# A change to a kernel

A Trainium2 kernel in raw Bass. Each change is traced through the code before it is run; then its result is given, and at the end why.

## The inputs

From the reference program:

~~~python
kernel_name = 'mk_vit_tower_cls_d1_tok_img256_r4_bac19c'
~~~

The reference program's inputs, by name, type and shape:

~~~text
x: float32 [8, 64, 128, 64]
cls_tok: float32 [1, 1, 64]
L0_tok_W: float32 [64, 1152]
L0_attn_WQ: float32 [64, 64]
L0_attn_WK: float32 [64, 64]
L0_attn_WV: float32 [64, 64]
L0_ffn_Wr: float32 [64, 8]
L0_ffn_br: float32 [8]
L0_ffn_W1: float32 [8, 64, 64]
L0_ffn_b1: float32 [8, 64]
L0_ffn_g1: float32 [8, 64]
L0_ffn_be1: float32 [8, 64]
L0_ffn_m1: float32 [8, 64]
L0_ffn_v1: float32 [8, 64]
L0_ffn_W2: float32 [8, 64, 64]
L0_ffn_b2: float32 [8, 64]
L0_ffn_g2: float32 [8, 64]
L0_ffn_be2: float32 [8, 64]
L0_ffn_m2: float32 [8, 64]
L0_ffn_v2: float32 [8, 64]
L0_ffn_Wo: float32 [8, 64, 64]
L0_ffn_bo: float32 [8, 64]
~~~

## The kernel

This version passes the check below. Parts that the changes do not touch are left out, as marked.

~~~python
from contextlib import ExitStack
import numpy as np
import concourse.bass as bass
from concourse import mybir
F32 = mybir.dt.float32
F32R = mybir.dt.float32r
ALU = mybir.AluOpType
ACT = mybir.ActivationFunctionType
AX = mybir.AxisListType.X
NB, C, T, V = 8, 64, 128, 64
D = 64
NTOK = 16
PATCH = 16
STEP = 8
S = V * NTOK
# ... lines 16 to 20 left out
NEXP, NPAIR = 8, 4
CH = 512
QG = 4
SCALE = 1.0 / np.sqrt(D)
# ... lines 25 to 36 left out
def tower(nc, x, cls_tok, tok_W, WQ, WK, WV, Wr, br, W1, b1, g1, be1, m1, v1,
# ... lines 38 to 45 left out
    with ctx:
# ... lines 47 to 49 left out
        WB = XW[:, 0:4096].rearrange("p (e s) -> p e s", e=NEXP)
# ... lines 51 to 58 left out
        bo2 = sb("bo2", [64, 2, D])
# ... lines 60 to 71 left out
        E2T = sb("E2T", [128, NB, CH])
        h1 = [h_.rearrange("p (c a s) -> p c a s", c=2, a=NPAIR)
              for h_ in (sb("h1", [128, 2 * NPAIR * CH])[:, :], X1[:, :])]
# ... lines 75 to 91 left out
        W1f = sb("W1f", [128, NEXP * D])
        W2f = sb("W2f", [128, NPAIR, D])
        Wof = sb("Wof", [128, NEXP, D])
        c2sel = sb("c2sel", [64, NEXP * 24])
        negc2 = sb("negc2", [128, NEXP])
        WrB = sb("WrB", [128, 2 * NEXP])
        brB = sb("brB", [128, NEXP])
# ... lines 99 to 102 left out
        s1, c1 = bn_s[:, 0, :], bn_c[:, 0, :]
# ... lines 104 to 114 left out
        gl9 = sb("gl9", [128, 9, NEXP])
        gw9 = sb("gw9", [128, 9, NEXP])
# ... lines 117 to 124 left out
        t2c = sb("t2c", [64, NEXP, 8])
# ... lines 126 to 134 left out
        wTc = EPs[0:NEXP, CH:CH + 128]
        e2tok = e232[:, :, :].rearrange("p (i c) d -> p c i d", c=2)
        O32 = [xc[:, QG * i:QG * i + QG, :] for i in range(2)]
        t2 = [[PT[1][:, e, :] for e in range(NEXP)],
              [(EPs[:, CH * e:CH * e + CH] if e < 4 else t2b[:, e - 4, :]) for e in range(NEXP)]]
# ... lines 140 to 142 left out
        MM = pb("MM", [128, 2 * CH])
        M0, M1 = MM[:, 0:CH], MM[:, CH:2 * CH]
        L1p = [[Sp[i][:, CH * c:CH * c + CH] for c in range(2)] for i in range(2)]
        L2p = [[PTp[0][:, :], PTp[1][:, :]], L1p[0]]
        yP = [[M0, M1], L1p[1]]
        Q0, Q1 = L1p[1]
        ld_first, ld_w0, ld_w, ld_ffn, ld_bn, st_cls = (
            sem(n) for n in "ld_first ld_w0 ld_w ld_ffn ld_bn st_cls".split())
# ... lines 151 to 154 left out
        y_ready, z_done, zt_ready, h_done = (
            sem(n) for n in "y_ready z_done zt_ready h_done".split())
# ... lines 157 to 167 left out
        a0_done, ot_done, pv_done, pvs_done, h2_done = (
            sem(n) for n in "a0_done ot_done pv_done pvs_done h2_done".split())
# ... lines 170 to 175 left out
        l1_ready, h1_done, l2_ready, t_done = (
            sem(n) for n in "l1_ready h1_done l2_ready t_done".split())
# ... lines 178 to 180 left out
        st_half = [sem(f"st_half{c}") for c in range(2)]
        once = {
            "pool_steps": """const_set const_set const_set const_set ag_z gwp_z bo_z wr_z u0_z pick_made pick_made c_var c_rstd bn_var bn_m bn_rstd bn_scale bn_ms bn_shift
                bn_c2z bn_diag bn_w2
                k_h1 k_h2 t_pvs k_var k_rstd t_varA t_rstdA t_varB t_rstdB c_t""".split(),
            "act_steps": """c_sq a_copied a_copied a_copied a_copied bn_Tc c_e0Tc
# ... lines 187 to 196 stand in the diff
        def nth(step, n):
            engine, = (steps for steps in once.values() if step in steps)
            return [0, *(place + 1 for place, name in enumerate(engine) if name == step)][max(n, 0)]
        def up_to_last(batches):
            return min(batches, NB) if isinstance(batches, int) else batches
        def at(value):
# ... lines 203 to 222 left out
        def _(sp):
# ... lines 224 to 241 left out
            for half in range(2):
                sp.dma_start(W1f[64 * half:64 * half + 64, :].rearrange("p (e h) -> p e h", e=NEXP),
                               W1.rearrange("e d h -> d e h")).then_inc(ld_ffn, 16)
            for half in range(2):
                sp.dma_start(W2f[64 * half:64 * half + 64, :, :],
                               W2.rearrange("(a s) h k -> s h a k", s=2)[half, :, :, :]).then_inc(ld_ffn, 16)
            for half in range(2):
                sp.dma_start(Wof[64 * half:64 * half + 64, :, :], Wo.rearrange("e h k -> h e k")).then_inc(ld_ffn, 16)
            sp.wait_ge(pool_steps, nth("wr_z", 1))
            for c in range(2):
                sp.dma_start(WrB[64 * c:64 * c + 64, NEXP * c:NEXP * c + NEXP], Wr).then_inc(ld_ffn, 16)
            for c in range(2):
                sp.dma_start(bo2[NEXP * c:NEXP * c + NEXP, c, :], bo).then_inc(ld_ffn, 16)
            sp.dma_start(brB[:, :], br.rearrange("(a e) -> a e", a=1).to_broadcast([128, NEXP])).then_inc(ld_ffn, 16)
            with sp.Fori(1, NB // 2) as j:
# ... lines 257 to 264 left out
            with sp.Fori(0, NB) as b:
# ... lines 266 to 271 left out
        def _(pool):
# ... lines 273 to 279 left out
            pool.memset(bo2[:, :, :], 0.0).then_inc(pool_steps, 1)
# ... lines 281 to 288 left out
            for r in range(2):
                rows = slice(64 * r, 64 * r + 64)
                pool.tensor_copy(pick[rows, :, :, :], eye2[rows, 0:2 * NEXP].rearrange("p (c a s) -> p a c s", c=2, s=2)[:, :, :, r]
# ... lines 292 to 294 left out
            pool.tensor_scalar(st[:, 2, 0:1], st[:, 1, 0:1], 1.0 / D, EPS_LN, ALU.mult, ALU.add).then_inc(pool_steps, 1)
# ... lines 296 to 299 left out
            pool.tensor_scalar(bn[:, 1, :, :], bn[:, 1, :, :], 1.0, EPS_BN, ALU.mult, ALU.add).then_inc(pool_steps, 1)
# ... lines 301 to 309 left out
            pool.tensor_tensor(bn_c[:, :, :], bn[:, 2, :, :], bn[:, 4, :, :], ALU.add).then_inc(pool_steps, 1)
            pool.wait_ge(pool_steps, nth("bn_shift", 1))
            pool.memset(c2sel[:, :], 0.0).then_inc(pool_steps, 1)
# ... lines 313 to 315 left out
            def ln1_rstd(b):
                pool.wait_ge(n1_ss, at(b + 1))
                pool.sem_inc(passed_pool)
                pool.tensor_scalar(st[:, 2, :], st[:, 1, :], 1.0 / D, EPS_LN, ALU.mult, ALU.add).then_inc(n1_var, 1)
# ... lines 320 to 328 left out
            def add_rest(b, g):
# ... lines 330 to 335 left out
                pool.tensor_tensor(hb, hb, pv[:, :, :], ALU.add).then_inc(pvs_done, 1)
# ... lines 337 to 340 left out
                pool.tensor_tensor(hb, hb, ot[:, :, :], ALU.add).then_inc(h2_done, 1)
            def ln2_rstd(b):
                pool.wait_ge(n2_ss, at(b + 1))
                pool.sem_inc(passed_pool)
                pool.tensor_scalar(st2[:, 2, :], st2[:, 1, :], 1.0 / D, EPS_LN, ALU.mult, ALU.add).then_inc(n2_var, 1)
# ... lines 346 to 348 left out
            def feat_sum(b):
# ... lines 350 to 353 left out
                pool.tensor_tensor(facc[:, :, :], facc[:, :, :], E2T[:, bass.ds(b, 1), :], ALU.add).then_inc(facc_done, 1)
# ... lines 355 to 357 left out
            pool.wait_ge(ld_ffn, 16 * 11)
# ... lines 359 to 361 left out
            def body(b, q, first=False, last=False):
                late, end = 1 if first else 0, 1 if last else 0
                for t in range(NT):
                    if t < NT - 1:
                        tri(b, t + 1)
                    elif not last:
                        tri(b + 1, 0)
                    if not first:
                        if t == 2 + end:
                            add_rest(b - 1, 1)
                        if t == 5:
                            ln2_rstd(b - 1)
                        if t == 7 and not last:
                            feat_sum(b - 1)
                    if not last:
                        if t == 1 + late:
                            ln1_rstd(b + 1)
                    if t == 6 + late:
                        add_rest(b, 0)
                    if t == 4 and last:
                        class_h()
            def class_h():
                pool.wait_ge(dve_steps, nth("k_a0", 1))
                pool.tensor_tensor(ccx[:, :], v0B[0:8, :], clsS[:, 6:7].to_broadcast([8, D]), ALU.mult).then_inc(pool_steps, 1)
                pool.wait_ge(pool_steps, nth("k_h1", 1))
                pool.tensor_tensor(h2c[:, :], ccx[:, :], c0B[0:8, :], ALU.add).then_inc(pool_steps, 1)
            def class_rstd():
                pool.wait_ge(dve_steps, nth("k_ss", 1))
                pool.tensor_scalar(clsS[:, 10:11], clsS[:, 9:10], 1.0 / D, EPS_LN, ALU.mult, ALU.add).then_inc(pool_steps, 1)
                pool.wait_ge(pool_steps, nth("k_var", 1))
                pool.tensor_tensor(clsS[:, 11:12], clsS[:, 10:11], cst[0:8, 8:9], ALU.pow).then_inc(pool_steps, 1)
            body(0, 0, first=True)
            with pool.Fori(0, NB // 2 - 1) as j:
                body(2 * j + 1, 1)
                body(2 * j + 2, 0)
            body(NB - 1, 1, last=True)
# ... lines 398 to 401 left out
            pool.tensor_tensor(last, last, pv[:, :, :], ALU.add).then_inc(pool_steps, 1)
            class_rstd()
            for name, half in (("A", slice(0, QG)), ("B", slice(QG, NT))):
                pool.wait_ge(dve_steps, nth("t_ss" + name, 1))
                pool.tensor_scalar(st2[:, 2, half], st2[:, 1, half], 1.0 / D, EPS_LN, ALU.mult, ALU.add).then_inc(pool_steps, 1)
                pool.wait_ge(pool_steps, nth("t_var" + name, 1))
                pool.tensor_tensor(st2[:, 3, half], st2[:, 2, half], cst[:, 8:8 + QG], ALU.pow).then_inc(pool_steps, 1)
            def resid(b, c):
                hb = Hb(b, QG * c, QG)
                pool.tensor_tensor(hb, hb, wob[:, QG * c:QG * c + QG, :], ALU.add).then_inc(hw_done, 1)
# ... lines 412 to 415 left out
            pool.tensor_tensor(h2c[:, :], h2c[:, :], wob[0:8, NT, :], ALU.add).then_inc(hw_done, 1)
            with pool.Fori(0, NB) as b:
# ... lines 418 to 420 left out
        def _(act):
# ... lines 422 to 434 left out
            act.wait_ge(pe_steps, nth("a_ready", 1))
            for i in range(2):
                copy(A32[:, i, :], M1[:, 0:D]).then_inc(act_steps, 1)
            copy(AT32[:, :], M1[0:64, D:2 * D]).then_inc(act_steps, 1)
            copy(WVT[:, :], M1[:, 2 * D:3 * D]).then_inc(act_steps, 1)
            def z_copy(b):
                act.wait_ge(y_ready, at(b + 1))
                act.wait_ge(zt_ready, at(b))
                copy(Zv, M0[:, :].rearrange("p (n v) -> p v n", n=NTOK)).then_inc(z_done, 1)
            def h_copy(b):
                act.wait_ge(zt_ready, at(b + 1))
                copy(Hb(b).rearrange("p (c i) d -> p c i d", c=2), M0[:, :].rearrange("p (i c d) -> p c i d", c=2, d=D))\
                    .then_inc(h_done, 1)
# ... lines 448 to 450 left out
            def et_copy(b, q):
                act.wait_ge(et_ready, at(b + 1))
                copy(eT[q][:, :], M1[:, :]).then_inc(et_done, 1)
# ... lines 454 to 457 left out
            def g_copy(b, q, first=False):
                act.wait_ge(g_ready, at(b + 1))
                if first:
                    copy(G[q][:, 0:CH], M1[:, :]).then_inc(g0_done, 1)
                copy(G[q][:, CH:S], PTp[0][:, :]).then_inc(g1_done, 1)
                if not first:
                    copy(G[q][:, 0:CH], M1[:, :]).then_inc(g0_done, 1)
            def expo(b, q, t):
# ... lines 466 to 468 left out
                act.activation(EP[:, t % 2, n:n + 128], Sp[t % 2][:, n:n + 128], ACT.Exp, bias=negm[q][:, t:t + 1],
                               scale=SCALE).then_inc(exp_done, 1)
                if t > 0:
                    act.activation(EP[:, t % 2, 0:n], Sp[t % 2][:, 0:n], ACT.Exp, bias=negm[q][:, t:t + 1],
                                   scale=SCALE).then_inc(left_done, 1)
# ... lines 474 to 481 left out
            def u_copy(b, g):
                act.wait_ge(u_ready, at(2 * b + g + 1))
                act.wait_ge(o_ready, at(2 * b + g - 1))
                if g == 0:
                    act.wait_ge(pool_steps, nth("u0_z", 1))
                    copy(U2[0][0:64, :], M1[0:64, :]).then_inc(u_done, 1)
                    copy(U2[0][64:128, 128:CH], M1[64:128, 128:CH]).then_inc(u_done, 1)
                else:
                    copy(U2[1][:, :], M1[:, :]).then_inc(u_done, 1)
            def class_exp(b, g):
                act.wait_ge(p0_arg, at(2 * b + g + 1))
                act.activation(pz[:, 1, :], pz[:, 0, :], ACT.Exp).then_inc(p0_exp, 1)
            def ln2_sq(b):
                act.wait_ge(n2_cent, at(b + 1))
                act.wait_ge(e2t_ready, at(b))
                act.activation(e232[:, :, :], xc2[:, :, :], ACT.Square).then_inc(n2_sq, 1)
# ... lines 498 to 506 stand in the diff
            h_copy(0)
            act.wait_ge(pe_steps, nth("c_e0T", 1))
            copy(e0T[:, :], M1[0:64, 3 * D:3 * D + 128]).then_inc(act_steps, 1)
            ln1_sq(0, 0)
            act.wait_ge(pe_steps, nth("bn_rows", 1))
            copy(s2B, Q0[:, 0:NPAIR * D]).then_inc(act_steps, 1)
            act.wait_ge(pool_steps, nth("bn_c2z", 1))
            for s, c2 in enumerate((Q0[:, 256:260], Q1[:, 256:260])):
                act.activation(negc2[:, s:NEXP:2], c2, ACT.Copy, scale=-1.0).then_inc(act_steps, 1)
            for s, c2 in enumerate((Q0[0:64, 256:260], Q1[0:64, 256:260])):
                copy(c2sel[:, 25 * s + 8::50], c2).then_inc(act_steps, 1)
            et_copy(0, 0)
            g_copy(0, 0, first=True)
            act.wait_ge(pe_steps, nth("c_vec", 1))
# ... lines 521 to 528 left out
            def body(b, q, first=False, last=False, y_next=True):
                late, end = 1 if first else 0, 1 if last else 0
                for t in range(NT):
                    if t > 0:
                        pt_copy(b, t - 1)
                    elif not first:
# ... lines 535 to 541 left out
                    if t == 7 and y_next:
# ... lines 543 to 547 left out
                    if t == 7 and y_next:
                        h_copy(b + 2)
                    if t == 0 and first:
                        h_copy(1)
                    if t == late and not last:
                        ln1_sq(b + 1, 1 - q)
                    if not first:
# ... lines 555 to 566 stand in the diff
                        if t == 7 and last:
                            class_exp(b, 1)
                            e2t_copy(b - 1, M0)
                        elif t == 7:
                            e2t_copy(b - 1, M1)
                    if t == 5:
# ... lines 573 to 578 stand in the diff
            def h1_half(b, p, c):
                act.wait_ge(l1_ready, at(8 * b + 2 * p + c + 1))
                act.wait_ge(l2_ready, at(8 * (b - 1) + 2 * p - 6))
                act.activation(h1[b % 2][:, c, p, :], L1p[p % 2][c], ACT.Relu, bias=c1[:, p:p + 1],
                               scale=s1[:, p:p + 1]).then_inc(h1_done, 1)
            def h1_pair(b, p):
                h1_half(b, p, 0)
                h1_half(b, p, 1)
            body(0, 0, first=True)
            with act.Fori(0, NB // 2 - 2) as j:
                body(2 * j + 1, 1)
                body(2 * j + 2, 0)
            body(NB - 3, 1)
            body(NB - 2, 0, y_next=False)
            body(NB - 1, 1, last=True, y_next=False)
            b = NB - 1
            def last_sq(name, half):
                act.wait_ge(dve_steps, nth("t_cent" + name, 1))
                act.activation(sq[:, half, :], xc2[:, half, :], ACT.Square).then_inc(act_steps, 1)
            act.wait_ge(pe_steps, nth("t_u46", 1))
            act.wait_ge(o_ready, 2 * NB - 2)
            copy(UT[:, 0:3 * 128], M1[:, 0:3 * 128]).then_inc(act_steps, 1)
            pt_copy(b, NT - 1)
# ... lines 602 to 624 stand in the diff
            def y_copy(b, c):
# ... lines 626 to 636 stand in the diff
                for n in range(6 + 4 * b, min(10 + 4 * b, NPAIR * NB)):
                    h1_pair(n // NPAIR, n % NPAIR)
            y_copy(NB - 1, 0)
            y_copy(NB - 1, 1)
        @block.vector
        def _(dve):
            dve.wait_ge(ld_first, 32)
            dve.tensor_tensor(eye2[:, :], ident[:, 0:D], ident[:, D:2 * D], ALU.add).then_inc(eye2_done, 1)
# ... lines 645 to 653 left out
            dve.tensor_scalar(c1B[:, :], c0B[:, :], st[:, 0, 0:1], None, ALU.add).then_inc(dve_steps, 1)
# ... lines 655 to 657 left out
            dve.tensor_tensor(Wef[:, 0:4, 0, :], sumE[:, 0:4, :], sumO[:, 0:4, :], ALU.add).then_inc(dve_steps, 1)
# ... lines 659 to 664 left out
            def ln1_centre(b):
                dve.wait_ge(h_done, at(b + 1))
# ... lines 667 to 671 left out
                dve.tensor_tensor(xc[:, :, :], Hb(b), bc(st[:, 0, :], D), ALU.add).then_inc(n1_cent, 1)
# ... lines 673 to 700 left out
            def class_arg(b, q, g):
                ts = slice(QG * g, QG * g + QG)
                dve.wait_ge(negm_done, at(8 * b + 4 * g + 4))
                dve.scalar_tensor_tensor(out=pz[:, 0, :], in0=sr[q][:, g:NT:2, 0], scalar=SCALE, in1=negm[q][:, ts],
                                         op0=ALU.mult, op1=ALU.add).then_inc(p0_arg, 1)
            def p0_rest(b, q, g):
# ... lines 707 to 712 left out
                dve.scalar_tensor_tensor(out=pz[:, 3, :], in0=rsum[q][:, ts], scalar=EPS_SUM, in1=pz[:, 2, :],
                                         op0=ALU.add, op1=ALU.add).then_inc(tot_done, 1)
# ... lines 715 to 719 left out
            def o_norm(b, g):
                dve.wait_ge(o_ready, at(2 * b + g + 1))
                dve.wait_ge(h2_done, at(2 * b + g))
                dve.tensor_tensor(ot[:, :, :], M1[:, 0:QG * D].rearrange("p (t d) -> p t d", d=D), bc(pz[:, 3, :], D),
                                  ALU.mult).then_inc(ot_done, 1)
            def ln2_centre(b):
# ... lines 726 to 731 left out
                dve.tensor_tensor(xc2[:, :, :], Hb(b), bc(st2[:, 0, :], D), ALU.add).then_inc(n2_cent, 1)
# ... lines 733 to 745 left out
            def class_max():
                dve.wait_ge(pe_steps, nth("k_r0T", 1))
                dve.reduce_max(clsS[:, 0:1], M0[0:8, 0:128], AX).then_inc(dve_steps, 1)
                dve.wait_ge(dve_steps, nth("k_max", 1))
                dve.tensor_scalar(clsS[:, 1:2], clsS[:, 0:1], w00[0:8, 0:1], -SCALE, ALU.max, ALU.mult).then_inc(dve_steps, 1)
                dve.wait_ge(dve_steps, nth("k_max2", 1))
                dve.scalar_tensor_tensor(out=clsS[:, 2:3], in0=w00[0:8, 0:1], scalar=SCALE, in1=clsS[:, 1:2],
                                         op0=ALU.mult, op1=ALU.add).then_inc(dve_steps, 1)
            def class_weight():
# ... lines 755 to 757 left out
                dve.wait_ge(dve_steps, nth("k_p0", 1))
                dve.tensor_scalar(clsS[:, 5:6], clsS[:, 4:5], EPS_SUM, None, ALU.add).then_inc(dve_steps, 1)
                dve.wait_ge(dve_steps, nth("k_tot", 1))
                dve.reciprocal(clsS[:, 5:6], clsS[:, 5:6]).then_inc(dve_steps, 1)
                dve.wait_ge(dve_steps, nth("k_rc", 1))
                dve.tensor_tensor(clsS[:, 6:7], clsS[:, 4:5], clsS[:, 5:6], ALU.mult).then_inc(dve_steps, 1)
            def class_centre():
                dve.wait_ge(pool_steps, nth("k_h2", 1))
                dve.reduce_sum(clsS[:, 7:8], h2c[:, :], AX).then_inc(dve_steps, 1)
                dve.wait_ge(dve_steps, nth("k_sum", 1))
                dve.tensor_scalar(clsS[:, 8:9], clsS[:, 7:8], -1.0 / D, None, ALU.mult).then_inc(dve_steps, 1)
                dve.wait_ge(dve_steps, nth("k_mean", 1))
                dve.tensor_scalar(ccx[:, :], h2c[:, :], clsS[:, 8:9], None, ALU.add).then_inc(dve_steps, 1)
# ... lines 771 to 777 stand in the diff
                        smax(b, q, t + 1)
# ... lines 779 to 788 stand in the diff
                        if t == late:
                            ln1_centre(b + 1)
                        if t == 1 + late:
                            ln1_ss(b + 1, 1 - q)
                        if t == 2 + late:
# ... lines 794 to 796 left out
                    if not first:
# ... lines 798 to 801 left out
                        if t == 2 + end:
                            o_norm(b - 1, 1)
                        if t == 3 + end:
                            ln2_centre(b - 1)
                        if t == 5 and not last:
                            ln2_ss(b - 1)
                    if t == 4:
                        class_arg(b, q, 0)
                    if t == 5:
# ... lines 811 to 816 stand in the diff
                        if t == 2:
                            class_max()
                        if t == 4:
                            class_weight()
                        if t == 5:
                            class_centre()
                            ln2_ss(b - 1)
                        if t == 6:
                            class_ss()
            body(0, 0, first=True)
            dve.wait_ge(act_steps, nth("c_vecc", 2))
            dve.wait_ge(dve_steps, nth("c_e0", 1))
# ... lines 829 to 838 stand in the diff
                dve.tensor_scalar(st2[:, 0, half], st2[:, 0, half], -1.0 / D, None, ALU.mult).then_inc(dve_steps, 1)
                dve.wait_ge(dve_steps, nth("t_mean" + name, 1))
                dve.tensor_tensor(xc2[:, half, :], Hb(b, half.start, QG), bc(st2[:, 0, half], D), ALU.add).then_inc(dve_steps, 1)
            def last_ss(name, half):
                dve.wait_ge(act_steps, nth("t_sq" + name, 1))
                dve.reduce_sum(st2[:, 1, half], sq[:, half, :], AX).then_inc(dve_steps, 1)
            def last_add(t, o):
                dve.scalar_tensor_tensor(out=H[:, b, D * t:D * t + D], in0=o, scalar=pz[:, 3, t - QG:t - QG + 1],
                                         in1=H[:, b, D * t:D * t + D], op0=ALU.mult, op1=ALU.add,
# ... lines 848 to 857 left out
            dve.wait_ge(pe_steps, nth("t_o46", 1))
            for t in range(QG, NT - 1):
                last_add(t, M1[:, D * (t - QG):D * (t - QG) + D])
# ... lines 861 to 863 left out
            dve.wait_ge(pe_steps, nth("t_o7", 1))
            last_add(NT - 1, M0[:, 128:128 + D])
# ... lines 866 to 870 left out
            dve.tensor_tensor(facc[:, 0, :], facc[:, 0, :], E2T[:, b - 1, :], ALU.add).then_inc(facc_done, 1)
            dve.wait_ge(e2t_ready, NB - 1)
            last_e(0, A).then_inc(dve_steps, 1)
            dve.wait_ge(pe_steps, nth("c_l1", 1))
            dve.tensor_tensor(h1c[:, :, :], PTp[1][:, 352:384].rearrange("p (a n) -> p a n", n=8), bc(s1, 8), ALU.mult).then_inc(dve_steps, 1)
            dve.wait_ge(dve_steps, nth("c_hs", 1))
            dve.tensor_tensor(h1c[:, :, :], h1c[:, :, :], bc(c1, 8), ALU.add).then_inc(dve_steps, 1)
# ... lines 878 to 880 left out
            dve.wait_ge(pe_steps, nth("q_lf", 1))
            dve.scalar_tensor_tensor(out=gl9[:, :, :], in0=M0[:, 0:72].rearrange("p (t e) -> p t e", e=NEXP), scalar=1.0 / NB,
                                     in1=bct(brB[:, :], 9), op0=ALU.mult, op1=ALU.add).then_inc(dve_steps, 1)
            dve.wait_ge(pe_steps, nth("c_l2", 1))
            for s in range(2):
                dve.tensor_tensor(t2c[:, s:NEXP:2, :], (PTp[s][0:64, 0:32]).rearrange("p (a n) -> p a n", n=8),
                                  bc(negc2[0:64, s:NEXP:2], 8), ALU.max).then_inc(dve_steps, 1)
            dve.wait_ge(pe_steps, nth("q_lg", 1))
            dve.wait_ge(dve_steps, nth("q_lga", 1))
            dve.scalar_tensor_tensor(out=gl9[:, 0:NT, :], in0=M0[:, 0:64].rearrange("p (t e) -> p t e", e=NEXP),
                                     scalar=1.0 / NB, in1=gl9[:, 0:NT, :], op0=ALU.mult, op1=ALU.add).then_inc(dve_steps, 1)
# ... lines 892 to 894 left out
            dve.tensor_tensor(gl9[:, :, :], gl9[:, :, :], bc(gs9[:, 0, :], NEXP), ALU.subtract).then_inc(dve_steps, 1)
# ... lines 896 to 900 left out
            for r in range(2):
                dve.tensor_tensor(gwp[:, :, r, 0:2 * NEXP].rearrange("p i (c e) -> p i c e", c=2),
                                  gl9[:, 0:NT, :].rearrange("p (i c) e -> p i c e", c=2),
                                  gs9[:, 2, 0:NT].rearrange("p (i c) -> p i c", c=2).unsqueeze(3).to_broadcast([128, QG, 2, NEXP]),
                                  ALU.mult).then_inc(dve_steps, 1)
            dve.tensor_tensor(gw9[:, NT:NT + 1, :], gl9[:, NT:NT + 1, :], bc(gs9[:, 2, NT:NT + 1], NEXP), ALU.mult).then_inc(dve_steps, 1)
            dve.wait_ge(pe_steps, nth("q_wT", 1))
            dve.tensor_copy(wT[:, 256:CH], M1[:, 0:256]).then_inc(dve_steps, 1)
# ... lines 909 to 915 left out
            def out_add(b, c):
# ... lines 917 to 920 left out
                dve.tensor_tensor(O32[c][:, :, :], y[:, :, 0, :], Hb(b, QG * c, QG), ALU.add).then_inc(oa_done, 1)
                dve.wait_ge(oa_done, at(2 * b + c + 1))
                dve.tensor_tensor(O32[c][:, :, :], y[:, :, 1, :], O32[c][:, :, :], ALU.add).then_inc(o_done, 1)
            dve.wait_ge(pe_steps, nth("q_wb", 1))
            dve.tensor_copy(wob[:, 0:NT, :].rearrange("p (c i) d -> p i c d", c=2), M0[:, :].rearrange("p (i c d) -> p i c d", c=2, d=D))
            dve.tensor_copy(wob[:, NT, :], M1[:, 0:D]).then_inc(dve_steps, 1)
            for p in range(NPAIR):
                dve.wait_ge(act_steps, nth("q_bcc", p + 1))
# ... lines 929 to 931 left out
            dve.tensor_tensor(Oc[:, :], M1[0:8, 192:192 + D], h2c[:, :], ALU.add).then_inc(oc_done, 1)
# ... lines 933 to 945 left out
        def _(pe):
            ON = dict(start=True, stop=True)
# ... lines 948 to 968 left out
            def y_part(b, n, j0):
                if n == 0 and j0 == 0:
                    pe.wait_ge(ld_xa[b], 32)
                    pe.wait_ge(h_done, at(b))
                if n == 0 and j0 == 8:
                    pe.wait_ge(ld_x[b], 32)
                for c in range(2):
                    vs = slice(32 * c, 32 * c + 32)
                    rows = slice(64 * c, 64 * c + 64)
                    if n < 4:
                        pe.matmul(M0[rows, 32 * j0:32 * j0 + 256], Wef[:, n, 0, :], X[b][:, j0:j0 + 8, n, vs],
                                  start=(n == 0), stop=False, skip_group_check=True)
                    else:
                        j1 = min(j0 + 9, 16)
                        pe.matmul(M0[rows, 32 * j0:32 * (j1 - 1)], Wef[:, n - 4, 1, :], X[b][:, j0 + 1:j1, n - 4, vs],
# ... lines 984 to 986 left out
            def y_pad(q):
                for c in range(2):
                    ins = pe.matmul(M0[64 * c:64 * c + 64, CH - 32:CH], Wef[64:128, 4, 1, :], X[q][64:128, 15, 3, 32 * c:32 * c + 32],
                                    start=False, stop=True, skip_group_check=True)
                return ins
            def y_piece(b, q, n):
                if n == 0:
                    pe.wait_ge(ld_x[q], at(16 * b + 32 - 16 * q))
                    pe.wait_ge(h_done, at(b))
                for c in range(2):
                    vs = slice(32 * c, 32 * c + 32)
                    if n < 4:
                        pe.matmul(M0[64 * c:64 * c + 64, :], Wef[:, n, 0, :], X[q][:, :, n, vs],
                                  start=(n == 0), stop=False, skip_group_check=True)
                    else:
                        pe.matmul(M0[64 * c:64 * c + 64, 0:CH - 32], Wef[:, n - 4, 1, :], X[q][:, 1:16, n - 4, vs],
# ... lines 1003 to 1005 left out
            def z_turn(b):
                pe.wait_ge(z_done, at(b + 1))
                for i in range(QG):
                    ins = pe.transpose(M0[:, 128 * i:128 * i + 128], Z[:, 128 * i:128 * i + 128], ident[:, :])
                ins.then_inc(zt_ready, 1)
            def e_turn(b, q):
                pe.wait_ge(e_done, at(b + 1))
                pe.wait_ge(ot_done, at(2 * (b - 1)))
                for i in range(QG):
                    ins = pe.transpose(M1[:, 128 * i:128 * i + 128], e32[q][:, 2 * i:2 * i + 2, :], ident[:, :])
                ins.then_inc(et_ready, 1)
            def g_pair(b, q, late=0):
                pe.wait_ge(et_done, at(b + 1))
                pe.wait_ge(pt_done, at(NCH * (b - 1) + 3 + 2 * late))
                for c in range(2):
                    rows = slice(64 * c, 64 * c + 64)
                    ins = pe.matmul((M1, PTp[0])[c][:, :], A32[rows, :, :], eT[q][rows, :], **ON)
                ins.then_inc(g_ready, 1)
            def sr_turn(b, q, late=0):
                pe.wait_ge(pt_done, at(NCH * (b - 1) + 4 + 2 * late))
                for i in range(QG):
                    ins = pe.matmul(PTp[1][:, 384 + 4 * i:388 + 4 * i], eT[q][:, 128 * i:128 * i + 128], agT[:, :], **ON)
                ins.then_inc(sr_ready, 1)
            def score(b, q, t):
# ... lines 1030 to 1035 left out
                for s in range(2):
                    for c in range(2):
                        rows = slice(64 * c, 64 * c + 64)
                        ins = pe.matmul(Sp[t % 2][64 * s:64 * s + 64, CH * c:CH * c + CH],
                                        G[q][rows, 128 * t + 64 * s:128 * t + 64 * s + 64], eT[q][rows, :], **ON)
# ... lines 1041 to 1055 left out
            def u_last(first, last, bank, c0):
                for k in range(QG + last + 1):
                    lo, hi = 128 * max(first, k - QG), 128 * last + 128
                    top = D if k % 4 in (1, 2) else 0
                    ins = pe.matmul(bank[top:top + D, c0 + lo - 128 * first:c0 + hi - 128 * first], e32[1][:, place(k), :],
# ... lines 1061 to 1063 left out
            def u_group(b, q, g, lo=0, hi=None):
# ... lines 1065 to 1073 left out
                for k in range(lo, hi):
# ... lines 1075 to 1077 left out
                    ins = pe.matmul(M1[half, q0:CH], e32[q][:, place(k), :], PT[g][:, k, q0:CH],
# ... lines 1079 to 1081 left out
            def o_group(b, g):
                pe.wait_ge(u_done, at(3 * b + g + 2))
                for i in range(QG):
                    ins = pe.matmul(M1[:, D * i:D * i + D], U2[g][:, 128 * i:128 * i + 128], WVT[:, :], **ON)
# ... lines 1086 to 1095 left out
            pe.matmul(M1[0:64, D:2 * D], qkv[:, 1, :], qkv[:, 0, :], **ON)
            for row in (0, 64):
                pe.matmul(M1[row:row + 64, 0:D], qkv[:, 0, :], qkv[:, 1, :], **ON)
                ins = pe.matmul(M1[row:row + 64, 2 * D:3 * D], qkv[:, 2, :], ident[0:64, 0:64], **ON)
# ... lines 1100 to 1104 left out
            pe.transpose(M1[:, 320:360], bnr[:, :], ident[0:40, 0:40]).then_inc(pe_steps, 1)
# ... lines 1106 to 1108 left out
            pe.transpose(M1[0:64, 3 * D:3 * D + 128], e0B[:, :], ident[:, :]).then_inc(pe_steps, 1)
# ... lines 1110 to 1112 left out
            for s in range(2):
                pe.matmul(Q0[64 * s:64 * s + 64, 0:NPAIR * D], onesf[:, 0:64],
                          dgs.rearrange("p (a n) -> p a n", a=NPAIR)[:, :, 64 * s:64 * s + 64], **ON)
            for c in range(2):
                for s in range(2):
                    rows = slice(64 * s, 64 * s + 64)
                    ins = pe.matmul((Q0, Q1)[s][64 * c:64 * c + 64, 256:260], ident[rows, rows], bn_c[rows, 1, :], **ON)
# ... lines 1120 to 1126 left out
            for c in range(2):
                pe.matmul(Q0[64 * c:64 * c + 64, 384:385], AT32[:, :], e0T[:, 0:1], **ON)
            pe.matmul(Q0[:, 385:386], A32[0:64, :, :], e0T[:, 0:1], **ON)
            pe.matmul(Q0[:, 0:D], e0T[:, :], AT32[:, :], **ON)
            pe.matmul(Q0[:, D:2 * D], e0T[:, :], A32[0:64, 0, :], **ON)
            pe.matmul(Q0[:, 2 * D:3 * D], e0T[:, :], WVT[0:64, :], **ON).then_inc(pe_steps, 1)
            score(0, 0, 0)
            pe.wait_ge(act_steps, nth("c_ag", 2))
            sr_turn(0, 0)
            pe.wait_ge(act_steps, nth("c_vecc", 2))
            score(0, 0, 1)
            for n in range(4, 8):
# ... lines 1139 to 1159 stand in the diff
                for t in range(NT):
                    if t < NT - 2:
                        score(b, q, t + 2)
                    if t == 0 and first:
                        z_turn(1)
                    if not last:
# ... lines 1166 to 1174 left out
                    if not first:
                        if t == 0:
                            u_group(b - 1, 1 - q, 1, 0, QG if last else 2 * QG)
                        if t == 1 + end:
# ... lines 1179 to 1181 left out
                    if y_next:
                        for n in ((), (0, 1), (2, 3), (4,), (5,), (6,), (7,), ())[t]:
                            y_piece(b + 2, q, n)
                        if t == 7:
                            z_turn(b + 2)
                    if t == 3 + late and not last:
                        g_pair(b + 1, 1 - q, late)
                    if t == 4 + late:
# ... lines 1190 to 1209 stand in the diff
                body(2 * j + 1, 1)
                body(2 * j + 2, 0)
            body(NB - 3, 1)
            body(NB - 2, 0, y_next=False)
            body(NB - 1, 1, last=True, y_next=False)
            b = NB - 1
            pe.wait_ge(pool_steps, nth("bn_w2", 1))
            def layer1(b, p):
# ... lines 1218 to 1225 stand in the diff
                        rows = slice(64 * c, 64 * c + 64)
                        ins = pe.matmul(L1p[p % 2][c][64 * s:64 * s + 64, :], W1f[rows, 128 * p + 64 * s:128 * p + 64 * s + 64],
                                        E2T[rows, b, :], **ON)
                        if s == 1:
                            ins.then_inc(l1_ready, 1)
            def layer2(b, p):
# ... lines 1232 to 1239 left out
                if (b, p) == (NB - 2, 3):
                    pe.wait_ge(h1_done, 8 * (NB - 1) + 6)
                pe.wait_ge(h1_done, at(8 * b + 2 * p + 2))
                for c in range(2):
                    for s in range(2):
                        rows = slice(64 * s, 64 * s + 64)
                        ins = pe.matmul(l2_bank(b, p)[s][64 * c:64 * c + 64, :], W2f[rows, p, :], h1[b % 2][rows, c, p, :], **ON)
                        if c == 1:
                            ins.then_inc(l2_ready, 1)
            def layer3(b, j):
# ... lines 1250 to 1254 left out
                elif j == 0:
                    pe.wait_ge(h1_done, 8 * NB)
                pe.wait_ge(t_done, at(8 * b + 2 * j + 2))
                for s in range(2):
                    for c in range(2):
                        rows = slice(64 * c, 64 * c + 64)
                        ins = pe.matmul(yP[b // (NB - 1)][c][64 * s:64 * s + 64, :], Wof[rows, 2 * j + s, :], t2[b % 2][2 * j + s][rows, :],
                                        start=(j == 0), stop=(j == NPAIR - 1), skip_group_check=True)
                ins.then_inc(l3_ready, 1)
            def turn_out(b, c):
                pe.wait_ge(y_done, at(2 * b + c + 1))
                for i in range(QG):
                    ins = pe.transpose(yP[b // (NB - 1)][c][:, 128 * i:128 * i + 128], yT[c][:, 128 * i:128 * i + 128], ident[:, :])
# ... lines 1268 to 1274 stand in the diff
                    rows = slice(64 * r, 64 * r + 64)
                    ins = pe.matmul(L1p[1 - i % 2][r], pick[rows, i, :, :], wT[rows, :], **ON)
                ins.then_inc(pe_steps, 1)
            pe.wait_ge(act_steps, nth("t_u46c", 1))
            for i in range(3):
                ins = pe.matmul(M1[:, D * i:D * i + D], UT[:, 128 * i:128 * i + 128], WVT[:, :], **ON)
            ins.then_inc(pe_steps, 1)
# ... lines 1282 to 1304 stand in the diff
                    rows = slice(64 * s, 64 * s + 64)
# ... lines 1306 to 1320 stand in the diff
            pe.wait_ge(dve_steps, nth("q_wc", 1))
            pe.transpose(M0[0:NEXP, 256:384], gw9[:, NT, :], ident[:, :]).then_inc(pe_steps, 1)
            pe.wait_ge(act_steps, nth("q_wTa", 1))
            pe.wait_ge(dve_steps, nth("q_wTd", 1))
            weight_rows(0)
            pe.wait_ge(act_steps, nth("q_wTc", 1))
            for i in range(QG):
                pe.matmul(M0[:, 128 * i:128 * i + 128], wT[0:64, 128 * i:128 * i + 128], bo2[:, :, :], **ON)
            pe.matmul(M1[:, 0:D], wTc[:, :], bo2[0:NEXP, 0, :], **ON).then_inc(pe_steps, 1)
            weight_rows(1)
            layer2(0, 1)
# ... lines 1332 to 1349 stand in the diff
                for n in range(first, min(first + count, NPAIR * NB)):
                    layer1(n // NPAIR, n % NPAIR)
            for b in range(1, NB):
                layer2(b, 0)
                layer3(b - 1, 2)
# ... lines 1355 to 1392 left out
~~~

## The check

Each version is built for the chip and then run in the instruction-level simulator with its race detector on. The run must end, and the outputs must be finite and agree with the reference within bounds. A version can fail by a data race, a semaphore race, a deadlock, NaN or inf, wrong values, a read of memory that it has not written, or a refusal by the build. The simulator fills memory that was never written with NaN and refuses most reads of bytes that still belong to an earlier tile. The race detector takes semaphore waits and drains, with what follows from them, as order. Queue order serves between TensorE's matmuls and transposes, except in the row-tile case below; on another engine it does not order a compute instruction's write after an earlier compute instruction's read, whatever the distance. It also counts as data races, when nothing orders them, two engines on one PSUM bank and 32-partition quadrant, reads included; two matmuls from different row tiles of one tiling mode into one bank and quadrant; and two Pool instructions in which different Q7 cores both read or both write the same 16 partitions, the cores being counted from each operand's start partition. A wait on an engine's compute instruction covers its earlier compute instructions. Most reads of SBUF or PSUM bytes last written under another tensor's name are refused, padding included.

## Change 1, to the kernel above

~~~diff
--- before.py
+++ after.py
@@ -187,10 +187,10 @@
                 bn_row bn_neg bn_neg bn_c2 bn_c2 c_ag c_ag c_vecc c_vecc
                 k_exp k_sq t_u46c t_sqA t_u7c k_eTc q_cmc t_sqB q_exp q_wTa q_wTc q_bcc q_bcc q_bcc q_bcc c_y""".split(),
             "dve_steps": """c_sum c_mean c_cent wef_done wef_done wef_done c_ss c_e0 c_w00p c_w00
-                bn_bo k_max k_max2 k_neg k_p0 k_tot k_rc k_a0 k_sum k_mean k_cent k_ss
+                bn_bo k_max k_max2 k_neg k_p0 k_tot k_rc k_a0 k_sum k_mean k_cent bn_bo k_ss
                 t_sumA t_meanA t_centA t_h46 t_h46 t_h46 t_ssA k_e2 t_h7 t_meanB t_centB t_ssB t_e c_hs c_ha c_h1
                 q_lga c_m c_m q_lgb q_mx q_sub q_sum q_rc q_w q_w q_wc q_wTd q_wbc""".split(),
-            "pe_steps": """a_ready bn_T c_e0T bn_rows c_vec q_bo q_bo k_r0T t_u46 t_o46 t_u7 k_eT t_o7 c_l1 q_lf c_l2 q_lg
+            "pe_steps": """a_ready bn_T c_e0T bn_rows c_vec q_bo k_r0T q_bo t_u46 t_o46 t_u7 k_eT t_o7 c_l1 q_lf c_l2 q_lg
                 q_wT q_bc q_wb q_bc q_bc q_bc c_l3 c_tr""".split(),
         }
         pool_steps, act_steps, dve_steps, pe_steps = (sem(engine) for engine in once)
@@ -498,9 +498,9 @@
             def e2t_copy(b, bank):
                 act.wait_ge(e2t_ready, at(b + 1))
                 copy(E2T[:, bass.ds(b, 1), :], bank[:, :].unsqueeze(1)).then_inc(e2t_done, 1)
-            def h1_first(c):
-                act.wait_ge(l1_ready, c + 1)
-                act.activation(h1[0][:, c, 0, :], M0, ACT.Relu, bias=c1[:, 0:1], scale=s1[:, 0:1]).then_inc(h1_done, 1)
+            def h1_first(p, c):
+                act.wait_ge(l1_ready, 2 * p + c + 1)
+                act.activation(h1[0][:, c, p, :], M0, ACT.Relu, bias=c1[:, p:p + 1], scale=s1[:, p:p + 1]).then_inc(h1_done, 1)
             z_copy(0)
             act.wait_ge(pe_steps, nth("bn_T", 1))
             copy(bn[:, :, :, :], M1[:, 320:360].rearrange("p (n l a) -> p n l a", n=5, l=2)).then_inc(act_steps, 1)
@@ -555,12 +555,12 @@
                         if t == 1:
                             class_exp(b - 1, 1)
                             u_copy(b - 1, 1)
-                        if t == 3 and last:
-                            h1_first(0)
+                        if t == 3 and not y_next:
+                            h1_first(end, 0)
                         if t == 4 + end:
                             ln2_sq(b - 1)
-                        if t == 4 and last:
-                            h1_first(1)
+                        if t == 4 and not y_next:
+                            h1_first(end, 1)
                         if t == 6 and last:
                             act.wait_ge(dve_steps, nth("k_cent", 1))
                             act.activation(e2c[:, :], ccx[:, :], ACT.Square).then_inc(act_steps, 1)
@@ -573,6 +573,8 @@
                         class_exp(b, 0)
                     if t == 5 + late:
                         u_copy(b, 0)
+                    if t in (5, 6) and last:
+                        h1_first(2, t - 5)
                     if t == 3 and last:
                         act.wait_ge(dve_steps, nth("k_neg", 1))
                         act.activation(clsS[:, 3:4], clsS[:, 2:3], ACT.Exp).then_inc(act_steps, 1)
@@ -602,23 +604,23 @@
             last_sq("A", slice(0, QG))
             act.wait_ge(pe_steps, nth("t_u7", 1))
             copy(UT[:, 3 * 128:CH], M0[:, 0:128]).then_inc(act_steps, 1)
-            h1_half(0, 1, 0)
+            h1_half(0, 3, 0)
             act.wait_ge(pe_steps, nth("k_eT", 1))
             copy(e2cT[:, :], PTp[0][0:64, 128:136]).then_inc(act_steps, 1)
             copy(f64[:, :], PTp[0][0:64, 144:272]).then_inc(act_steps, 1)
             last_sq("B", slice(QG, NT))
-            h1_half(0, 1, 1)
-            h1_pair(0, 2)
-            h1_pair(0, 3)
+            h1_half(0, 3, 1)
+            h1_pair(1, 0)
+            h1_pair(1, 1)
             e2t_copy(b, M1)
-            h1_pair(1, 0)
+            h1_pair(1, 2)
             act.wait_ge(dve_steps, nth("q_sub", 1))
             act.activation(gl9[:, :, :], gl9[:, :, :], ACT.Exp).then_inc(act_steps, 1)
-            h1_pair(1, 1)
+            h1_pair(1, 3)
             act.wait_ge(pe_steps, nth("q_wT", 1))
             copy(wT[:, 0:256], M0[:, 0:256]).then_inc(act_steps, 1)
             copy(wTc[:, :], M0[0:NEXP, 256:384]).then_inc(act_steps, 1)
-            h1_pair(1, 2)
+            h1_pair(2, 0)
             for i in range(NPAIR):
                 act.wait_ge(pe_steps, nth("q_bc", i + 1))
                 copy(WB[:, 2 * i:2 * i + 2, :], Sp[1 - i % 2][:, :].rearrange("p (e s) -> p e s", e=2)).then_inc(act_steps, 1)
@@ -626,11 +628,9 @@
                 act.wait_ge(l3_ready, at(4 * b + 4))
                 act.wait_ge(tr_ready, at(2 * b + c - 1))
                 copy(yT[c][:, :], yP[b // (NB - 1)][c]).then_inc(y_done, 1)
-            h1_pair(1, 3)
+            h1_pair(2, 1)
             act.wait_ge(pe_steps, nth("c_l3", 1))
             copy(yTc[:, :], M1[0:64, 128:136]).then_inc(act_steps, 1)
-            h1_pair(2, 0)
-            h1_pair(2, 1)
             for b in range(1, NB):
                 y_copy(b - 1, 0)
                 y_copy(b - 1, 1)
@@ -771,7 +771,7 @@
             def class_ss():
                 dve.wait_ge(act_steps, nth("k_sq", 1))
                 dve.reduce_sum(clsS[:, 9:10], e2c[:, :], AX).then_inc(dve_steps, 1)
-            def body(b, q, first=False, last=False):
+            def body(b, q, first=False, last=False, y_next=True):
                 late, end = 1 if first else 0, 1 if last else 0
                 for t in range(NT):
                     if t < NT - 1:
@@ -779,10 +779,6 @@
                     if t == 6 and last:
                         class_arg(b, q, 1)
                     mask(b, q, t)
-                    if t == 0 and last:
-                        dve.wait_ge(pe_steps, nth("q_bo", 2))
-                        dve.tensor_tensor(bo2[0:2 * NEXP, :, :], M0[0:2 * NEXP, 128:256].rearrange("p (c d) -> p c d", c=2),
-                                          bo2[0:2 * NEXP, :, :], ALU.add).then_inc(dve_steps, 1)
                     if t == NT - 1 and not last:
                         smax(b + 1, 1 - q, 0)
                     if not last:
@@ -811,6 +807,10 @@
                         p0_rest(b, q, 0)
                     if t == 6 + late:
                         o_norm(b, 0)
+                    if t == 6 and not y_next:
+                        dve.wait_ge(pe_steps, nth("q_bo", 1 + end))
+                        dve.tensor_tensor(bo2[0:2 * NEXP, end, :], M1[0:2 * NEXP, 4 * D:5 * D], bo2[0:2 * NEXP, end, :],
+                                          ALU.add).then_inc(dve_steps, 1)
                     if t == 6 and not first:
                         ln2_e(b - 1)
                     if last:
@@ -829,10 +829,12 @@
             dve.tensor_tensor(c1B[:, :], e0B[:, :], ag[:, 1, :], ALU.mult).then_inc(dve_steps, 1)
             dve.wait_ge(dve_steps, nth("c_w00p", 1))
             dve.reduce_sum(w00[:, :], c1B[:, :], AX).then_inc(dve_steps, 1)
-            with dve.Fori(0, NB // 2 - 1) as j:
+            with dve.Fori(0, NB // 2 - 2) as j:
                 body(2 * j + 1, 1)
                 body(2 * j + 2, 0)
-            body(NB - 1, 1, last=True)
+            body(NB - 3, 1)
+            body(NB - 2, 0, y_next=False)
+            body(NB - 1, 1, last=True, y_next=False)
             b = NB - 1
             p0_rest(b, 1, 1)
             def last_centre(name, half):
@@ -1139,21 +1141,23 @@
                 y_part(1, n, 8)
             def bias_rows(c):
                 pe.wait_ge(ld_ffn, 16 * 11)
-                pe.wait_ge(h_done, NB)
                 for e in range(NEXP):
                     k = 24 * e + 8 - 8 * c
-                    ins = pe.matmul(M0[0:2 * NEXP, 128 + D * c:128 + D * c + D], c2sel[:, k:k + 16], Wof[0:64, e, :],
+                    ins = pe.matmul(M1[0:2 * NEXP, 4 * D:5 * D], c2sel[:, k:k + 16], Wof[0:64, e, :],
                                     start=(e == 0), stop=(e == NEXP - 1))
                 ins.then_inc(pe_steps, 1)
-            def layer1_first(c):
-                if c == 0:
+            def layer1_first(p, c):
+                if p == 0 and c == 0:
+                    pe.wait_ge(ld_ffn, 16 * 11)
                     pe.wait_ge(e2t_done, 1)
+                    pe.wait_ge(h_done, NB)
+                else:
+                    pe.wait_ge(h1_done, 2 * p + c)
+                if p == 1 and c == 0:
                     pe.wait_ge(dve_steps, nth("k_max", 1))
-                else:
-                    pe.wait_ge(h1_done, 1)
                 rows = slice(64 * c, 64 * c + 64)
                 for s in range(2):
-                    ins = pe.matmul(M0[64 * s:64 * s + 64, :], W1f[rows, 64 * s:64 * s + 64], E2T[rows, 0, :], **ON)
+                    ins = pe.matmul(M0[64 * s:64 * s + 64, :], W1f[rows, 128 * p + 64 * s:128 * p + 64 * s + 64], E2T[rows, 0, :], **ON)
                 ins.then_inc(l1_ready, 1)
             def body(b, q, first=False, last=False, y_next=True):
                 late, end = 1 if first else 0, 1 if last else 0
@@ -1190,20 +1194,25 @@
                         u_group(b, q, 0)
                     if t == 7 and not first and not last:
                         pe.wait_ge(ot_done, at(2 * b + 1))
+                        if not y_next:
+                            pe.wait_ge(dve_steps, nth("bn_bo", 1))
                         e2_turn(b - 1, M1)
-                    if t in (2, 3) and not y_next and not last:
-                        bias_rows(t - 2)
-                    if t in (2, 3) and last:
-                        layer1_first(t - 2)
+                    if t in (2, 3) and not y_next:
+                        layer1_first(end, t - 2)
+                    if t == 5 and not y_next:
+                        bias_rows(end)
+                    if t in (4, 5) and last:
+                        layer1_first(2, t - 4)
                     if t == 6 and last:
-                        pe.wait_ge(h1_done, 2)
+                        pe.wait_ge(h1_done, 6)
                         e2_turn(b - 1, M0)
                         pe.wait_ge(pt_done, NCH * b + 10)
                         pe.wait_ge(ot_done, 2 * b + 1)
+                        pe.wait_ge(dve_steps, nth("bn_bo", 2))
                         u_last(0, 2, M1, 0)
                     if t == 1 and last:
                         pe.wait_ge(r0_done, at(NB))
-                        pe.wait_ge(dve_steps, nth("bn_bo", 1))
+                        pe.wait_ge(h1_done, 2)
                         pe.transpose(M0[0:8, 0:128], r0max[:, :], ident[:, :]).then_inc(pe_steps, 1)
             body(0, 0, first=True)
             with pe.Fori(0, NB // 2 - 2) as j:
@@ -1218,8 +1227,10 @@
                 pe.wait_ge(e2t_done, at(b + 1))
                 if b == 0 and p < 2:
                     pe.wait_ge(p_done, at(8 * NB - 1 + p))
-                if (b, p) in ((1, 3), (2, 0)):
-                    pe.wait_ge(act_steps, nth("q_bcc", 3 if p else 4))
+                if (b, p) == (2, 1):
+                    pe.wait_ge(act_steps, nth("q_bcc", 3))
+                if (b, p) == (2, 2):
+                    pe.wait_ge(act_steps, nth("q_bcc", 4))
                 pe.wait_ge(h1_done, at(8 * b + 2 * p - 2))
                 for s in range(2):
                     for c in range(2):
@@ -1268,7 +1279,7 @@
                 ins.then_inc(tr_ready, 1)
             def weight_rows(i):
                 if i < 2:
-                    pe.wait_ge(h1_done, 12 + 2 * i)
+                    pe.wait_ge(h1_done, 16 + 2 * i)
                 else:
                     pe.wait_ge(act_steps, nth("q_bcc", i - 1))
                 for r in range(2):
@@ -1282,23 +1293,23 @@
             pe.wait_ge(pt_done, NCH * NB)
             pe.wait_ge(e2t_done, NB - 1)
             u_last(3, 3, M0, 0)
-            layer1(0, 1)
+            layer1(0, 3)
             pe.wait_ge(dve_steps, nth("k_e2", 1))
             pe.transpose(PTp[0][0:64, 128:136], e2c[:, :], ident[0:8, 0:8])
             pe.matmul(PTp[0][0:64, 144:272], e2c[:, :], onesf[0:8, 0:128], **ON).then_inc(pe_steps, 1)
             pe.wait_ge(act_steps, nth("t_u7c", 1))
             pe.matmul(M0[:, 128:128 + D], UT[:, 3 * 128:CH], WVT[:, :], **ON).then_inc(pe_steps, 1)
-            layer1(0, 2)
+            layer1(1, 0)
             pe.wait_ge(act_steps, nth("q_cmc", 1))
             for p in range(NPAIR):
                 ins = pe.matmul(PTp[1][:, 352 + 8 * p:360 + 8 * p], W1f[0:64, 128 * p:128 * p + 128], e2cT[:, :], **ON)
             ins.then_inc(pe_steps, 1)
-            layer1(0, 3)
             pe.wait_ge(facc_done, NB)
             pe.wait_ge(dve_steps, nth("t_h7", 1))
             for i in range(QG):
                 pe.matmul(M0[:, 16 * i:16 * i + 16], facc[:, 0, 128 * i:128 * i + 128], WrB[:, :], **ON)
             pe.matmul(M0[:, 64:72], f64[:, :], WrB[0:64, 0:NEXP], **ON).then_inc(pe_steps, 1)
+            layer1(1, 1)
             pe.wait_ge(dve_steps, nth("c_h1", 1))
             for p in range(NPAIR):
                 for s in range(2):
@@ -1306,15 +1317,15 @@
                     ins = pe.matmul(PTp[s][0:64, 8 * p:8 * p + 8], W2f[rows, p, :], h1c[rows, p, :], **ON)
             ins.then_inc(pe_steps, 1)
             e2_turn(b, M1)
-            layer1(1, 0)
+            layer1(1, 2)
             pe.wait_ge(e2t_done, at(NB))
             pe.wait_ge(dve_steps, nth("q_lga", 1))
             for i in range(QG):
                 ins = pe.matmul(M0[:, 16 * i:16 * i + 16], E2T[:, b, 128 * i:128 * i + 128], WrB[:, :], **ON)
             ins.then_inc(pe_steps, 1)
             layer2(0, 0)
-            layer1(1, 1)
-            layer1(1, 2)
+            layer1(1, 3)
+            layer1(2, 0)
             pe.wait_ge(dve_steps, nth("q_w", 2))
             for i in range(QG):
                 pe.transpose((M0, M1)[i // 2][:, 128 * (i % 2):128 * (i % 2) + 128], gwp[:, i, :, :], ident[:, :])
@@ -1332,18 +1343,16 @@
             weight_rows(2)
             layer2(0, 2)
             weight_rows(3)
-            layer1(1, 3)
+            layer1(2, 1)
             pe.wait_ge(t_done, 4)
             pe.wait_ge(pool_steps, nth("c_t", 1))
             for e in range(NEXP):
                 ins = pe.matmul(M1[0:64, 128:136], Wof[0:64, e, :], t2c[:, e, :], start=(e == 0), stop=(e == NEXP - 1),
                                 skip_group_check=True)
             ins.then_inc(pe_steps, 1)
-            layer1(2, 0)
             layer2(0, 3)
             pe.wait_ge(act_steps, nth("c_y", 1))
             pe.transpose(M1[0:8, 192:192 + D], yTc[:, :], ident[0:64, 0:64]).then_inc(pe_steps, 1)
-            layer1(2, 1)
             layer3(0, 0)
             layer3(0, 1)
             def layer1_pairs(first, count):
~~~

### Trace

1. The hunks, in order.
- Step lists: `dve_steps` gains a second `bn_bo` after `k_cent` (the "before" list already shows one); `pe_steps` becomes `q_bo k_r0T q_bo`.
- ScalarE `h1_first(p, c)` reads all of M0, writes `h1[0][:, c, p, :]`, waits `l1_ready >= 2p+c+1`.
- ScalarE body: pair 0 in body 6 (t=3,4), pair 1 in body 7 (t=3,4), pair 2 in body 7 (t=5,6).
- ScalarE tail: pairs move up by two: (0,3), (1,0..3), (2,0), (2,1).
- VectorE: the single `bo2` add on M0 goes; two adds from `M1[0:16, 256:320]` come at t=6 of bodies 6 and 7; the loop is peeled.
- TensorE: `bias_rows` writes M1 columns 256:320, loses `h_done`; `layer1_first(p, c)`; new waits on `bn_bo`, `h1_done` 6 and 2.
- `layer1`: `q_bcc` waits move to (2,1), (2,2). `weight_rows` waits 16+2i. Tail renumbered.

2. Step places. TensorE increments in order: `bias_rows(0)` at body 6 t=5, the `r0max` transpose at body 7 t=1, `bias_rows(1)` at body 7 t=5. That is `q_bo k_r0T q_bo`. VectorE: first add at body 6 t=6, then `class_max`, `class_weight`, `class_centre` (ending `k_cent`, t=5), second add at t=6, then `class_ss`. That is `bn_bo k_max ... k_cent bn_bo k_ss`. Both lists agree with the code.

3. Peeled VectorE loop: `Fori(0, 2)` gives bodies 1 to 4, then 5, 6, 7. The parity q is unchanged. Same trips as before.

4. Counts. `l1_ready` rises once per `layer1_first`: 1,2 (body 6), 3,4,5,6 (body 7), then `layer1(0,3)` gives 7,8, matching `8b+2p+c+1` = 7, 8. `h1_done` follows the same order on ScalarE. Both end at 64.

5. M0 in body 6. `layer1_first(0,0)` waits `h_done >= 8`, the last `h_copy` read of M0, and `ld_ffn >= 176` (2+2+2+2+2+1 = 11 DMAs) for W1f. `e2t_done >= 1` covers `E2T[:, 0, :]`. c=1 waits `h1_done >= 1`, so the read of M0 ends before the other row tile writes. No `y_piece` runs with `y_next=False`. Closed by those waits.

6. M0 in body 7. The `r0max` transpose waits `h1_done >= 2`. `class_max` reads it after `k_r0T`. `layer1_first(1,0)` waits `h1_done >= 2` and `k_max`; then 3, 4, 5 for (1,1), (2,0), (2,1); `e2_turn(6, M0)` waits 6. Each write of M0 follows the preceding read.

7. Is `h1[0]` free earlier? It is its own tensor `h1`, with no earlier printed user. `s1`, `c1` come from Pool's `bn_shift`; ScalarE waited `bn_c2z` long before, which is later in the list.

8. `bias_rows(end)` on M1 at t=5. In the t=4 trip `u_group(b, q, 0)` writes `M1[half, q0:CH]`, which covers columns 256:320. ScalarE's `u_copy(b, 0)` reads all of M1 at its t=5. `bias_rows` has no wait of its own on `u_done`. If it is issued before `o_group(b, 0)`, it races with `u_copy`. `o_group` opens with `pe.wait_ge(u_done, at(3 * b + g + 2))`: for b=6, g=0 that is 20, and three increments per batch give 18+2 = 20, both copies. The call of `o_group(b, 0)` is not printed. The printed calls after `if not first:` include only `u_group` and the start of `t == 1 + end`; lines 1166 to 1174 and 1179 to 1181, both ahead of the new call in a trip, are left out. It must fall at t=4 after `u_group` (impossible, none is printed there), or at t=5 or t=6 ahead of the `u_group` line. The trip number is the deciding fact and is not shown. In body 7, `layer1_first(2,0)` waits only `h1_done >= 4` (ScalarE t=4), which does not cover `u_copy`. So the order rests on the unprinted call in both bodies.

9. If `o_group` precedes `bias_rows`, does `o_norm` collide with the bias matmuls? `o_norm(b, 0)` reads `M1[:, 0:256]` after `o_ready >= 2b+1`. `bias_rows` writes the same bank, partitions 0 to 15, quadrant 0. The Trainium skill, in "PSUM — Partial Sum Buffer", states that two engines on one bank and quadrant collide even at disjoint columns. `o_group` increments `o_ready` on or after its last matmul (lines 1086 onward left out), before the eight bias matmuls issue. `o_norm` waits only `o_ready` and `h2_done`. The wait on `q_bo` is placed after `o_norm` in the diff:
`if t == 6 + late: o_norm(b, 0)`, then `if t == 6 and not y_next: dve.wait_ge(pe_steps, nth("q_bo", 1 + end))`.
Could an earlier VectorE wait cover `bias_rows`? VectorE's `smax(b, q, t + 1)` reads scores. TensorE issues `score(b, q, t + 2)` at the top of trip t, so `score(b, 7)` opens trip 5, before `bias_rows`. VectorE's `smax(b, q, 7)` at its t=6 therefore covers TensorE only to the top of trip 5. No score follows in trip 6 for this batch; the next batch's score 0 is read by `smax(b + 1, 1 - q, 0)` at VectorE t=7, after `o_norm`. `mask` at t=6 follows the exp of score 6. `p0_rest` and `h2_done` trace to batch b-1 and to scores. No printed wait orders the bias matmuls before `o_norm`, and `bias_rows` does not wait `ot_done`.

10. The other placement. If `o_group(b, 0)` comes at t=6, after `bias_rows`, then `o_ready` covers the bias matmuls and step 9 closes. But then `bias_rows` is unordered against `u_copy(b, 0)`, reading the bank whose columns 256:320 it overwrites, as in step 8. A wait in unprinted trip-5 code that covers ScalarE's t=5 work would be needed; `u_copy` is late in that ScalarE trip. Both placements leave one unordered pair on M1 as printed.

11. After the add. `e2_turn(5, M1)` waits `bn_bo` 1; `u_last(0, 2, M1, 0)` waits `bn_bo` 2. The add takes one PSUM input at partition 0, legal. `bo2` is written by memset and DMA, and `q_bo` follows `ld_ffn`. The later `bo2` matmul follows later VectorE waits. `start=True` clears bits only, so the `o_group` data stays.

12. Tail. `layer1(0,3)` writes `Sp[1]` without the `p_done` wait (`b == 0 and p < 2` no longer fires). `pe.wait_ge(pt_done, NCH * NB)` precedes it; the last copy follows the transposes of the last batch's probabilities, which plausibly covers it, though those lines are left out. `weight_rows(0)` writes `Sp[1]` after `h1_done >= 16`, pair (1,3); `weight_rows(1)` writes `Sp[0]` after 18, pair (2,0). `layer1(2,1)` waits `q_bcc` 3 (`Sp[1]`), (2,2) waits 4. `h1_pair(2,0)` waits `l2_ready >= 2`, given by `layer2(0,0)`, issued before `layer1(2,0)`; `h1_pair(2,1)` waits 4, `layer2(0,1)`. No cycle appears.

13. Weighing. Counts, banks of M0 and the tail agree. The bias product now shares bank M1 with `u_copy` and `o_norm`, and on either placement of `o_group` one of them is unordered against it by the printed waits. First met in body 6. An unprinted wait could close it; the forecast is a PSUM data race.

Verdict before the run: it fails with a data race (chance of passing: 27 in 100).

### Result

The version failed with a data race.

~~~text
PsumBankConflict: PSUM bank conflict (core 0): DVE READ(MM) and the earlier PE WRITE(MM) both use PSUM bank 7, partitions 0-31, and nothing orders them: the earlier instruction is PE instruction #951 and engine DVE is only synchronized with PE instructions through #943.
Prior Instruction I-4053 :  PE Matmult out=[dt.float32@MM_set+768:[[1024, 16], [1, 64]]] in=[dt.float32@Wof_set+448:[[512, 64], [1, 64]], dt.float32@c2sel_set+176:[[192, 64], [1, 16]]] start_tensor_calc=False stop_tensor_calc=True tile_size=(64, 32) tile_position=(0, 0)  update:S[pe_steps]++1
Current Instruction I-2335 : DVE TensorTensor wait:S[h2_done]>=12 out=[dt.float32@ot_set:[[256, 128], [1, 256]]] in=[dt.float32@MM_set+512:[[1024, 128], [1, 256]], dt.float32@pz_set+12:[[20, 128], [1, 4], [0, 64]]] op=AluOpType.mult  update:S[ot_done]++1
~~~

## Trying a fix

Step 9 found it. `h2_done>=12` is `o_norm(6, 0)`; PE #951, `c2sel_set+176` into `MM_set+768`, is the eighth matmul of `bias_rows(0)`, and DVE is synchronized only through #943, eight earlier. The repair tried here orders the bias matmuls before `o_norm`, in both bodies.

~~~diff
--- before.py
+++ after.py
@@ -806,10 +806,10 @@
                     if t == 5:
                         p0_rest(b, q, 0)
-                    if t == 6 + late:
-                        o_norm(b, 0)
                     if t == 6 and not y_next:
                         dve.wait_ge(pe_steps, nth("q_bo", 1 + end))
                         dve.tensor_tensor(bo2[0:2 * NEXP, end, :], M1[0:2 * NEXP, 4 * D:5 * D], bo2[0:2 * NEXP, end, :],
                                           ALU.add).then_inc(dve_steps, 1)
+                    if t == 6 + late:
+                        o_norm(b, 0)
                     if t == 6 and not first:
                         ln2_e(b - 1)
~~~

The wait on `q_bo` now precedes `o_norm(b, 0)` in bodies 6 and 7, so both VectorE reads of M1 follow the bias matmuls. `bias_rows` waits on nothing from VectorE's trip 6, so no cycle appears, and the order of `dve_steps` stays. Later writers of M1 still wait for `ot_done` and `bn_bo`. What remains is a fault in body 7 or in the renumbered tail that the first one hid, where left-out lines matter; success is likelier than not. Chance of passing: 82 in 100.

The patched version passed the check.

The run confirms that waiting for `q_bo` before `o_norm(b, 0)` orders the M1 pair in bodies 6 and 7, and the renumbered tail passes with it; the version was not run on a chip. This cures the fault. Alternatively, with VectorE's order left as change 1 had it, `bias_rows` could wait for `ot_done` at 2b+1, the wait that stands before `e2_turn(b - 1, M1)` in body 6 and before `u_last` in body 7; no run tested that. With the patched order that wait would deadlock, since `o_norm(b, 0)` now comes after the wait on `q_bo`.

## Why change 1 failed

The rule that decides the case is in the message and in the Trainium skill, "PSUM — Partial Sum Buffer": two engines collide on one bank and quadrant even at disjoint columns.

Before the change `bias_rows` wrote M0, so M1 had no such writer. The add read M0 after its own wait on `q_bo`, and `o_norm` reads M1.

By that page a chip would raise a collision error and could read wrong values whenever the two accesses overlap (not run).

The trace in hindsight. Step 9 decided it, naming the bank, the quadrant, both instructions and the misplaced `q_bo` wait.

Steps 8 to 10 rested on the left-out call of `o_group(b, 0)`. The gap from #943 to #951 indicates that the call precedes `bias_rows`. That is step 9's placement, so step 10's race with `u_copy` does not arise: `u_done >= 20` covers it in body 6, and the patched version leaves those lines alone.

Step 8 says that `u_copy(b, 0)` reads all of M1; its two copies leave out columns 0 to 127 of partitions 64 to 127, but they do cover the bias columns. Step 7 is wrong that `s1` comes from `bn_shift`: that instruction writes `bn_c`, which holds `c1`, and the write of `bn_s`, which holds `s1`, is in left-out lines. Step 12 did so for the lost `p_done` wait before `layer1(0, 3)`. The patched version keeps both unchanged and the checker accepts them.

To carry over. When a matmul group is moved into spare columns of a PSUM bank already in use, list every ScalarE and VectorE access to that bank and quadrant near it. Check that each one is ordered after the group's last matmul, by waits or drains with what follows from them (such as a wait on it or on a later TensorE compute instruction), or that the group is ordered after the access; disjoint columns do not separate them.
